# A change to a kernel

A Trainium2 kernel in raw Bass. Each change is traced through the code before it is run; then its result is given, and at the end why.

## The inputs

From the reference program:

~~~python
kernel_name = 'mk_xattn_ffn_d1_seqx_r8_dfa3d9'
~~~

The reference program's inputs, by name, type and shape:

~~~text
x: float32 [8, 256, 128]
ctx_1024: float32 [8, 256, 128]
mask_BxSxS2_ik0: int32 [8, 256, 256]
L0_xattn_wq: float32 [128, 128]
L0_xattn_bq: float32 [128]
L0_xattn_wk: float32 [128, 128]
L0_xattn_bk: float32 [128]
L0_xattn_wv: float32 [128, 128]
L0_xattn_bv: float32 [128]
L0_xattn_wo: float32 [128, 128]
L0_xattn_bo: float32 [128]
L0_ffn_gate_w: float32 [4, 128, 2730]
L0_ffn_gate_b: float32 [4, 2730]
L0_ffn_up_w: float32 [4, 128, 2730]
L0_ffn_up_b: float32 [4, 2730]
L0_ffn_down_w: float32 [4, 2730, 128]
L0_ffn_down_b: float32 [4, 128]
L0_ffn_router_w: float32 [128, 4]
~~~

## The kernel

This version passes the check below. Parts that the changes do not touch are left out, as marked.

~~~python
from contextlib import ExitStack
import math
import concourse.bass as bass
from concourse import mybir
from concourse.alu_op_type import AluOpType as ALU
ACT = mybir.ActivationFunctionType
AX = mybir.AxisListType
F32, F32R, BF16, I32 = mybir.dt.float32, mybir.dt.float32r, mybir.dt.bfloat16, mybir.dt.int32
P = 128
B, S, D = 8, 256, 128
HEADS, DK = 16, 8
QT = S // P
G = 4
HG = HEADS // G
UNITS = QT * G
TOK = B * S
TILES = TOK // P
E, H = 4, 2730
FULL = H // P
TAIL = H - FULL * P
CH = FULL + 1
WRING = 3
TN = 512
TT = TOK // TN
GT = TN // P
STEPS = CH * TT
LAG = 2
UP0 = 64
SCALE = float(DK) ** -0.5
NEG = -3e38
LEAST = -3e38
EPS = 1e-5
C_ID, C_LOQ, C_LOK, C_HEAD, C_GE, C_GT, C_N = 0, P, P + 1, P + 2, P + 6, P + 22, P + 38
TASKS = [("TX", 1, 0), ("QK0", 2, 0), ("QK1", 3, 0), ("OVT1", 3, 2), ("QK2", 4, 2), ("OT", 5, 2), ("WO", 6, 0), ("QK3", 6, 2), ("V", 7, 0), ("OVT0", 7, 2)]
FRONT = ["TX", "QK0", "QK1", "QK2", "QK3", "V"]
POOL_LESS = G // 2
BACK = ["OVT1", "OT", "WO"]
EARLY = 3
TOP_LOGITS, TOP_WEIGHTS = 11, 16
LAST_TASKS = [("X1T0", 0, 0), ("X1T1", 1, 0), ("X1T2", 2, 0), ("XT0", 3, 0), ("OVT1", 3, 2), ("XT1", 4, 2),
              ("OT", 5, 2), ("WO", 6, 0), ("XT2", 6, 2), ("OVT0", 7, 2)]
FRONT_TASKS = ["TX", "QK0", "QK1", "V", "QK2", "QK3"]
def tasks_of(first, last):
    return LAST_TASKS if last else [t for t in TASKS if not (first and t[0] in BACK)]
def tasks_before(b, first):
    return 0 if first else len(TASKS) * b + len(tasks_of(True, False)) - len(TASKS)
def need(engine, sem, value):
    if not isinstance(value, int) or value > 0:
        engine.wait_ge(sem, value)
def program(nc, x, ctxT, mask, wts, bqk, bv, bo, consts, wfull, wtail, dbT, router, wscratch, out):
    ctx = ExitStack()
    with ctx:
        def sb(name, shape, dt=F32):
            return ctx.enter_context(nc.sbuf_tensor(name, shape, dt))
        def sem(name):
            return ctx.enter_context(nc.semaphore(name))
# ... lines 57 to 65 left out
        mv = sb("mv", [P, TILES, 2])
        rstd = sb("rstd", [P, TILES])
        expo = sb("expo", [P, TILES])
        one = sb("one", [P, 1])
        first = sb("first", [P, 1])
# ... lines 71 to 94 left out
        euler = sb("euler", [P, TILES])
        second = sb("second", [P, TILES])
        share = sb("share", [P, TILES])
# ... lines 98 to 108 left out
        wraw = [sb(f"wraw{r}", [P, 3 * P + 2]) for r in range(WRING)]
        whi = [sb(f"whi{r}", [P, 3 * P], F32R) for r in range(WRING)]
        wlo = [sb(f"wlo{r}", [P, 3 * P], F32R) for r in range(WRING)]
        wtraw = sb("wtraw", [P, 2 * P + 2])
        wbias = [sb(f"wbias{r}", [P, 2]) for r in range(WRING)]
# ... lines 114 to 120 left out
        gact, hid = ([f[:, n * TN:(n + 1) * TN] for n in range(2)] for f in flat[2:4])
        hhi = [sb(f"hhi{r}", [P, TN], F32R) for r in range(2)]
        hlo = [sb(f"hlo{r}", [P, TN], F32R) for r in range(2)]
        htail = [sb(f"htail{r}", [P, TN], F32R) for r in range(2)]
        mixed = [flat[t // 2][:, t % 2 * TN:(t % 2 + 1) * TN] for t in range(TT)]
        bank = [ctx.enter_context(nc.psum_tensor(f"bank{n}", [P, TN], F32)) for n in range(8)]
# ... lines 127 to 150 left out
        s_stat2, s_aggr2, s_var2 = sem("stats2_made"), sem("stats2_aggregated"), sem("variance2_made")
        s_rstd2, s_xn2 = sem("rstd2_made"), sem("xn2_made")
        s_xt, s_x1t = sem("last_xn2_transposed"), sem("last_x1_transposed")
        s_xhi, s_xlo = sem("xhi_made"), sem("last_xlo_made")
        s_rt, s_top2, s_rexp = sem("routed"), sem("router_vector_step"), sem("router_exp")
        s_wT, s_wTc, s_wst, s_mixb = sem("mixw_transposed"), sem("mixwT_copied"), sem("mixw_stored"), sem("mixb_loaded")
        s_raw = [sem(f"wraw_loaded{r}") for r in range(WRING)]
        s_rawt = sem("wtail_loaded")
        s_wh, s_w = sem("weights_high_made"), sem("weights_split")
        s_gate, s_up, s_down = sem("gate_done"), sem("up_done"), sem("down_done")
        s_silu, s_h, s_hhi, s_hlo = sem("silu_done"), sem("hidden_made"), sem("hidden_high"), sem("hidden_low")
        s_mix, s_add, s_addlast, s_out = sem("expert_mixed"), sem("acc_updated"), sem("last_acc_updated"), sem("out_stored")
        block = ctx.enter_context(nc.Block())
        def grouped(engine):
            def high_rows(g):
                return engine.tensor_tensor(qkhi[g % 2][:, :, :], qkf[g % 2][:, :, :],
                                            cst[:, C_LOQ:C_LOQ + 2].unsqueeze(2).to_broadcast([P, 2, S]), ALU.mult)
            def packed(slot, g):
                return engine.tensor_tensor(qkpack[slot][:, g, :, :], qkf[g % 2][:, :, :],
                                            qkhi[g % 2][:, :, :].bitcast(F32), ALU.subtract)
            def by_head(slot, g):
                return engine.tensor_tensor(qhead[slot][:, g, :, :],
                                            qkpack[slot][:, g, 0, :].bitcast(F32).unsqueeze(1).to_broadcast([P, HG, S]),
                                            cst[:, C_HEAD:C_HEAD + HG].unsqueeze(2).to_broadcast([P, HG, S]), ALU.mult)
            return high_rows, packed, by_head
        def batches(engine, core):
            core(0, 0, 0, True, False)
            with engine.Fori(0, (B - 2) // 2) as i:
                core(2 * i + 1, 1, i, False, False)
                core(2 * i + 2, 0, i + 1, False, False)
            core(B - 1, 1, (B - 1) // 2, False, True)
        def experts(engine, expert):
            expert(0, True)
            with engine.Fori(1, E) as e:
                expert(e, False)
        @block.sync
        def _(sp):
            by_tile = x.rearrange("(t p) c -> p t c", p=P)
            sp.dma_start(x1[:, 0:QT, :], by_tile[:, 0:QT, :]).then_inc(s_x0, 16)
            sp.dma_start(w4[:, :, :], wts).then_inc(s_w4, 16)
            sp.dma_start(x1[:, QT:2 * QT, :], by_tile[:, QT:2 * QT, :]).then_inc(s_xsecond, 16)
            sp.dma_start(ctx_sb[0][:, :], ctxT[:, 0:S]).then_inc(s_ctx[0], 16)
            sp.dma_start(cst[:, :], consts).then_inc(s_cst, 16)
            sp.dma_start(bqk_sb[:, :, :], bqk).then_inc(s_bqk, 16)
            sp.dma_start(x1[:, 2 * QT:TILES, :], by_tile[:, 2 * QT:TILES, :]).then_inc(s_x, 16)
            sp.dma_start(mask_sb[0][:, :, :], mask[0:S, :].rearrange("(t p) k -> p t k", p=P)).then_inc(s_mask[0], 16)
            sp.dma_start(bv_sb[:, :], bv.partition_broadcast(P)).then_inc(s_bvo, 16)
            sp.dma_start(bo_sb[:, :], bo.partition_broadcast(P)).then_inc(s_bvo, 16)
            def load_batch(b, slot):
                if not isinstance(b, int):
                    sp.wait_ge(s_task, tasks_before(b - 1, False))
                sp.dma_start(ctx_sb[slot][:, :], ctxT[:, bass.ds(b * S, S)]).then_inc(s_ctx[slot], 16)
                need(sp, s_mb, b - 1)
                sp.dma_start(mask_sb[slot][:, :, :],
                             mask[bass.ds(b * S, S), :].rearrange("(t p) k -> p t k", p=P)).then_inc(s_mask[slot], 16)
            load_batch(1, 1)
            sp.dma_start(db_sb[:, :], dbT).then_inc(s_ffnc, 16)
            sp.dma_start(rw[:, :], router).then_inc(s_ffnc, 16)
            with sp.Fori(0, (B - 2) // 2) as i:
                load_batch(2 * i + 2, 0)
                load_batch(2 * i + 3, 1)
            def load_chunk(e, c, r, before):
                need(sp, s_w, before)
                sp.dma_start(wraw[r][:, :], wfull[bass.ds((e * FULL + c) * P, P), :]).then_inc(s_raw[r], 16)
            def load_tail(e):
                need(sp, s_w, CH * e)
                sp.dma_start(wtraw[:, :], wtail[bass.ds(e * P, P), :]).then_inc(s_rawt, 16)
            def load_triple(e, c, head, first):
                for r in range(WRING):
                    if head:
                        load_chunk(e, c + r, r, 0 if first else CH * (e - 1) + FULL - WRING + r + 1)
                    else:
                        load_chunk(e, c + r, r, CH * e + c + r - WRING + 1)
            load_triple(0, 0, True, True)
            load_triple(0, WRING, False, True)
            sp.wait_ge(s_wTc, 1)
            sp.dma_start(wscratch.rearrange("(r p) -> r p", p=P), mixwT[:, :]).then_inc(s_wst, 16)
            sp.wait_ge(s_wst, 16)
            sp.dma_start(mixb[:, :], wscratch.partition_broadcast(P)).then_inc(s_mixb, 16)
            with sp.Fori(2, FULL // WRING) as i:
                load_triple(0, WRING * i, False, True)
            load_tail(0)
            with sp.Fori(1, E) as e:
                load_triple(e, 0, True, False)
                with sp.Fori(1, FULL // WRING) as i:
                    load_triple(e, WRING * i, False, False)
                load_tail(e)
            for t in range(TT):
                if t < TT // 2:
                    sp.wait_ge(s_add, TT * E + t + 1)
                else:
                    sp.wait_ge(s_addlast, t - TT // 2 + 1)
                sp.dma_start(out[:, t * TN:(t + 1) * TN], acc[:, t, :]).then_inc(s_out, 16)
            sp.wait_ge(s_out, 16 * TT)
        @block.gpsimd
        def _(pool):
            pool.memset(expo[:, :], -0.5).then_inc(s_psetup, 1)
            pool.memset(vaug[0][:, :, :, :], 0.0).then_inc(s_psetup, 1)
            pool.wait_ge(s_psetup, 2)
            pool.memset(vaug[0][:, :, :, DK:DK + 1], 1.0).then_inc(s_psetup, 1)
            def reciprocal_deviations(t0, t1, count):
                pool.wait_ge(s_var, count)
                pool.tensor_tensor(rstd[:, t0:t1], mv[:, t0:t1, 1], expo[:, t0:t1], ALU.pow).then_inc(s_rstd, 1)
            reciprocal_deviations(0, QT, 1)
            reciprocal_deviations(QT, 2 * QT, 2)
# ... lines 256 to 261 left out
            def add_bias(b):
                pool.tensor_tensor(x1[:, bass.ds(QT * b, QT), :], x1[:, bass.ds(QT * b, QT), :],
                                   bo_sb[:, :].unsqueeze(1).to_broadcast([P, QT, P]), ALU.add).then_inc(s_xb, 1)
# ... lines 265 to 275 left out
            for r in range(2):
                pool.memset(htail[r][:, :].bitcast(F32), 0.0).then_inc(s_psetup, 1)
            def qheads(b, slot, second):
                names, base = [t[0] for t in tasks_of(second, False)], tasks_before(b - 1, second)
                for g in range(G):
                    pool.wait_ge(s_read, base + names.index(f"QK{g}") + 1)
                    high_rows(g).then_inc(s_qkhi, 1)
                    if g == 0:
                        need(pool, s_sc, UNITS * (b - 1))
                    pool.wait_ge(s_qkhi, G * b + g + 1 - POOL_LESS)
                    packed(slot, g).then_inc(s_pack, 1)
                    pool.wait_ge(s_pack, G * b + g + 1 - POOL_LESS)
                    by_head(slot, g).then_inc(s_qh, 1)
                add_bias(b)
            qheads(1, 1, True)
            with pool.Fori(0, (B - 2) // 2) as i:
                qheads(2 * i + 2, 0, False)
                qheads(2 * i + 3, 1, False)
            pool.wait_ge(s_var2, 1)
            pool.tensor_tensor(rstd[:, 0:EARLY * GT], mv[:, 0:EARLY * GT, 1], expo[:, 0:EARLY * GT], ALU.pow).then_inc(s_rstd2, 1)
            pool.wait_ge(s_rstd2, 1)
            for k in range(EARLY):
                tiles = slice(GT * k, GT * (k + 1))
                pool.tensor_tensor(xn2[:, tiles, :], x1[:, tiles, :], mv[:, tiles, 0:1].to_broadcast([P, GT, P]),
                                   ALU.subtract).then_inc(s_centred, 1)
                pool.wait_ge(s_centred, k + 1)
                pool.tensor_tensor(xn2[:, tiles, :], xn2[:, tiles, :], rstd[:, tiles].unsqueeze(2).to_broadcast([P, GT, P]),
                                   ALU.mult).then_inc(s_xn2, 1)
            def split(raw, hi, lo, bias, count):
                w = hi.shape[-1]
                pool.tensor_tensor(hi[:, :], raw[:, 0:w], one[:, :].to_broadcast([P, w]), ALU.mult).then_inc(s_wh, 1)
                pool.tensor_copy(bias[:, :], raw[:, w:w + 2])
                pool.wait_ge(s_wh, count)
                pool.tensor_tensor(lo[:, :], raw[:, 0:w], hi[:, :].bitcast(F32), ALU.subtract).then_inc(s_w, 1)
            def add_shares(e, tiles=TT):
                for t in range(tiles):
                    pool.wait_ge(s_mix, TT * e + t + 1)
                    pool.tensor_tensor(acc[:, t, :], acc[:, t, :], mixed[t][:, :], ALU.add).then_inc(s_add, 1)
            def expert(e, first):
                def triple(c, head):
                    for r in range(WRING):
                        pool.wait_ge(s_raw[r], 16 * (FULL // WRING * e + (0 if head else c // WRING) + 1))
                        if not head:
                            pool.wait_ge(s_down, STEPS * e + TT * (c + r - WRING) + TT)
                        elif not first:
                            pool.wait_ge(s_down, STEPS * (e - 1) + TT * (FULL - WRING + r) + TT)
                        split(wraw[r], whi[r], wlo[r], wbias[r], CH * e + c + r + 1)
                    if head and first:
                        pool.wait_ge(s_var2, 2)
                        pool.tensor_tensor(rstd[:, EARLY * GT:TILES], mv[:, EARLY * GT:TILES, 1], expo[:, EARLY * GT:TILES],
                                           ALU.pow).then_inc(s_rstd2, 1)
                        pool.wait_ge(s_top2, TOP_LOGITS)
                        pool.tensor_tensor(second[:, :], euler[:, :], share[:, :], ALU.pow).then_inc(s_rexp, 1)
                    if head and not first:
                        add_shares(e - 1)
                triple(0, True)
                with pool.Fori(1, FULL // WRING) as i:
                    for r in range(WRING):
                        pool.wait_ge(s_raw[r], 16 * (FULL // WRING * e + i + 1))
                        pool.wait_ge(s_down, STEPS * e + TT * (WRING * i + r - WRING) + TT)
                        split(wraw[r], whi[r], wlo[r], wbias[r], CH * e + WRING * i + r + 1)
                pool.wait_ge(s_rawt, 16 * (e + 1))
                need(pool, s_down, STEPS * e)
                split(wtraw, wthi, wtlo, wtbias, CH * e + CH)
            experts(pool, expert)
            add_shares(E - 1, TT // 2)
        @block.scalar
        def _(act):
            def read_task(name, b, first, last, count, fb, fslot, bb):
                if name == "TX":
                    act.wait_ge(s_task, count)
                    act.activation(xnT[:, :], misc[:, 0:S], ACT.Copy).then_inc(s_read, 1)
                elif name[:2] == "QK":
                    g = int(name[2])
# ... lines 350 to 364 left out
            def half1(m, parity):
                act.wait_ge(s_pt, 2 * m + 2)
                need(act, s_pv, m - 1)
                act.activation(probT[parity][:, 2:4, :, :], ptb[1][:, :], ACT.Copy).then_inc(s_pt1, 1)
            def exponentials(m, u, half):
                if half == 0:
                    act.wait_ge(s_nt, m + 1)
                    need(act, s_pt, 2 * (m - 1))
                for j in (2 * half, 2 * half + 1):
                    ins = act.activation(prob[u % 2][:, j, :], masked[u % 2][:, j, :],
                                         ACT.Exp, bias=negtop[u % 4][:, j:j + 1], scale=SCALE)
                if half == 1:
                    ins.then_inc(s_exp, 1)
            def copy_ov(count, transposed):
                act.wait_ge(s_pv, count)
                need(act, s_task, transposed)
                act.activation(ov[:, :, :], ovb[:, :], ACT.Copy).then_inc(s_ov, 1)
            def core(b, slot, k, first, last):
                order = tasks_of(first, last)
                base = tasks_before(b, first)
                def run(u, pos):
                    for n, (name, at, where) in enumerate(order):
                        if (at, where) == (u, pos):
                            read_task(name, b, first, last, base + n + 1, b + 1, 1 - slot, b - 1)
# ... lines 389 to 412 left out
            for g in range(G):
                act.wait_ge(s_front, FRONT_TASKS.index(f"QK{g}") + 1)
                if g >= 2:
                    act.wait_ge(s_pack0 if g == 2 else s_pack, 1)
                for n in range(2):
                    ins = act.activation(qkf[g % 2][:, n, :], front_bank[g][:, n * S:(n + 1) * S], ACT.Identity,
# ... lines 419 to 427 left out
            def finish(n):
                if n == 1:
                    read_task("OT", B - 1, False, True, base + 2, 0, 0, B - 1)
                elif n == 2:
                    act.wait_ge(s_x1t, 1)
                    act.activation(acc[:, TT - 1, :], misc[:, :], ACT.Copy).then_inc(s_add, TT)
                elif n == 3:
                    act.wait_ge(s_xt, 1)
                    act.activation(xhi[TT - 1], bank[5][:, :], ACT.Copy).then_inc(s_xhi, 1)
            def high(c, t, step):
                act.wait_ge(s_h, step + 1)
                need(act, s_down, step - 1)
                if c == FULL:
                    act.activation(htail[t % 2][0:TAIL, :], hid[t % 2][0:TAIL, :], ACT.Copy).then_inc(s_hhi, 1)
                else:
                    act.activation(hhi[t % 2][:, :], hid[t % 2][:, :], ACT.Copy).then_inc(s_hhi, 1)
            def step(c, bias, t, number, first, before):
                rows = TAIL if c == FULL else P
                act.wait_ge(s_gate, number + 1)
                act.activation(gact[t % 2][0:rows, :], bank[t % 2][0:rows, :], ACT.Silu,
                               bias=bias[0:rows, 0:1]).then_inc(s_silu, 1)
                if not first:
                    high(before, (t - 1) % TT, number - 1)
            def expert(e, head):
                def chunk(c, c_is, bias, first_chunk):
                    for t in range(TT):
                        if head and first_chunk:
                            finish(t)
                        step(c_is, bias, t, STEPS * e + TT * c + t, head and first_chunk and t == 0,
                             FULL if first_chunk and t == 0 else (c_is if t else 0))
                for r in range(WRING):
                    chunk(r, 0, wbias[r], r == 0)
                with act.Fori(1, FULL // WRING) as i:
                    for r in range(WRING):
                        chunk(WRING * i + r, 0, wbias[r], False)
                chunk(FULL, FULL, wtbias, False)
# ... lines 464 to 466 left out
        def _(dve):
            def statistics(tiles):
                for t in tiles:
                    ins = dve.bn_stats(stat[:, t, :], x1[:, t, :])
                ins.then_inc(s_stat, 1)
            def variances(t0, t1, count):
                dve.wait_ge(s_stat, count - 1)
                for t in range(t0, t1):
                    ins = dve.bn_aggr(mv[:, t, :], stat[:, t, :])
                ins.then_inc(s_stat, 1)
                dve.wait_ge(s_stat, count)
                dve.tensor_scalar(mv[:, t0:t1, 1], mv[:, t0:t1, 1], EPS, None, ALU.add).then_inc(s_var, 1)
            def normalise(b):
                dve.wait_ge(s_rstd, b + 1 if isinstance(b, int) and b < 2 else 3)
                for qt in range(QT):
                    t = QT * b + qt
                    ins = dve.tensor_scalar(xn[:, qt, :], x1[:, bass.ds(t, 1), :], mv[:, bass.ds(t, 1), 0],
                                            rstd[:, bass.ds(t, 1)], ALU.subtract, ALU.mult)
                ins.then_inc(s_xn, 1)
            def bias_mask(b, slot, k):
                dve.wait_ge(s_mask[slot], 16 * (k + 1))
                need(dve, s_sc, UNITS * (b - 1))
                dve.tensor_scalar(maskb[slot][:, :, :], mask_sb[slot][:, :, :], 0.0, NEG, ALU.is_equal, ALU.mult).then_inc(s_mb, 1)
            def values(slot, source):
                return dve.tensor_tensor(vaug[slot][:, :, :, 0:DK],
                                         source[:, 0:S].rearrange("p (t h d) -> p t h d", t=QT, d=DK),
                                         bv_sb[:, :].rearrange("p (h d) -> p h d", d=DK).unsqueeze(1)
                                         .to_broadcast([P, QT, HEADS, DK]), ALU.add)
# ... lines 495 to 523 left out
            def variances2(t0, t1, batches_made):
                dve.wait_ge(s_stat2, batches_made)
                for t in range(t0, t1):
                    ins = dve.bn_aggr(mv[:, t, :], stat[:, t, :])
                ins.then_inc(s_aggr2, 1)
                dve.wait_ge(s_aggr2, 1 if t0 == 0 else 2)
                dve.tensor_scalar(mv[:, t0:t1, 1], mv[:, t0:t1, 1], EPS, None, ALU.add).then_inc(s_var2, 1)
            def core(b, slot, k, first, last):
                order = tasks_of(first, last)
                base = tasks_before(b, first)
                def run(u, pos):
                    for n, (name, at, where) in enumerate(order[:-1]):
                        if (at, where) == (u, pos):
                            read_task(name, base + n + 1, b + 1, 1 - slot, b - 1)
                for u in range(UNITS):
# ... lines 539 to 566 left out
                    if last and u == 1:
                        dve.wait_ge(s_ffnc, 32)
                        dve.tensor_copy(rsplit[:, 0, :], rw[:, :]).then_inc(s_rsplit, 1)
                        dve.wait_ge(s_rsplit, 1)
                        dve.tensor_tensor(rsplit[:, 1, :], rw[:, :], rsplit[:, 0, :].bitcast(F32), ALU.subtract).then_inc(s_rsplit, 1)
                    if u == 4 and not last:
                        bias_mask(b + 1, 1 - slot, k if slot == 0 else k + 1)
                    run(u, 2)
            def half0(m, parity):
                dve.wait_ge(s_pt, 2 * m + 1)
                need(dve, s_pv, m - 1)
                dve.tensor_copy(probT[parity][:, 0:2, :, :], ptb[0][:, :]).then_inc(s_pt0, 1)
# ... lines 579 to 607 left out
            def finish(n):
                if n == 0:
                    read_task("OVT1", base + 1, 0, 0, B - 1)
                elif n == 1:
                    read_task("WO", base + 3, 0, 0, B - 1)
                    variances2(EARLY * GT, TILES, B)
                elif n == 2:
                    dve.wait_ge(s_rstd2, 2)
                    for t in range(EARLY * GT, TILES):
                        ins = dve.tensor_scalar(xn2[:, t, :], x1[:, t, :], mv[:, t, 0:1], rstd[:, t:t + 1],
                                                ALU.subtract, ALU.mult)
                    ins.then_inc(s_xn2, 1)
                elif n == 3:
                    dve.wait_ge(s_xhi, TT)
                    dve.tensor_tensor(xlo[TT - 1], bank[5][:, :], xhi[TT - 1].bitcast(F32), ALU.subtract).then_inc(s_xlo, 1)
                    dve.wait_ge(s_psetup, 8)
                    dve.wait_ge(s_ffnc, 32)
# ... lines 625 to 628 left out
            def top_two(n):
                if n == 4:
                    dve.wait_ge(s_rt, 1)
                    logits = bank[6][:, 0:TILES * 2 * E].rearrange("p (t h e) -> p t e h", h=2, e=E)
                    dve.tensor_reduce(lg[:, :, :], logits, AX.X, ALU.add).then_inc(s_top2, 1)
                elif n == 5:
                    dve.wait_ge(s_top2, 1)
                    dve.tensor_tensor(cge[:, :, :, :], other, own, ALU.is_ge).then_inc(s_top2, 1)
                    dve.tensor_tensor(cgt[:, :, :, :], other, own, ALU.is_gt).then_inc(s_top2, 1)
                elif n == 6:
                    dve.wait_ge(s_top2, 3)
                    dve.tensor_reduce(ltop[:, :], lg[:, :, :], AX.X, ALU.max).then_inc(s_top2, 1)
                    dve.tensor_tensor(cge[:, :, :, :], cge[:, :, :, :], before, ALU.mult).then_inc(s_top2, 1)
                    dve.tensor_tensor(cgt[:, :, :, :], cgt[:, :, :, :], after, ALU.mult).then_inc(s_top2, 1)
                elif n == 7:
                    dve.wait_ge(s_top2, 6)
                    dve.tensor_tensor(cge[:, :, :, :], cge[:, :, :, :], cgt[:, :, :, :], ALU.add).then_inc(s_top2, 1)
                    dve.wait_ge(s_top2, 7)
                    dve.tensor_reduce(rank[:, :, :], cge[:, :, :, :], AX.X, ALU.add).then_inc(s_top2, 1)
                elif n == 8:
                    dve.wait_ge(s_top2, 8)
                    dve.scalar_tensor_tensor(out=lg[:, :, :], in0=rank[:, :, :], scalar=1.5, in1=lg[:, :, :],
                                             op0=ALU.is_lt, op1=ALU.mult).then_inc(s_top2, 1)
                    dve.wait_ge(s_top2, 9)
                    dve.tensor_reduce(wsum[:, :], lg[:, :, :], AX.X, ALU.add).then_inc(s_top2, 1)
                    dve.wait_ge(s_top2, 10)
                    dve.scalar_tensor_tensor(out=share[:, :], in0=ltop[:, :], scalar=-2.0, in1=wsum[:, :],
                                             op0=ALU.mult, op1=ALU.add).then_inc(s_top2, 1)
                elif n == 10:
                    dve.wait_ge(s_rexp, 1)
                    dve.scalar_tensor_tensor(out=wexp[:, :, :], in0=rank[:, :, :], scalar=0.5,
                                             in1=second[:, :].unsqueeze(2).to_broadcast([P, TILES, E]),
                                             op0=ALU.is_lt, op1=ALU.max).then_inc(s_top2, 1)
                    dve.tensor_scalar(wsum[:, :], second[:, :], 1.0, None, ALU.add).then_inc(s_top2, 1)
                    dve.wait_ge(s_top2, 13)
                    dve.reciprocal(share[:, :], wsum[:, :]).then_inc(s_top2, 1)
                    dve.scalar_tensor_tensor(out=rank[:, :, :], in0=rank[:, :, :], scalar=1.5, in1=wexp[:, :, :],
                                             op0=ALU.is_lt, op1=ALU.mult).then_inc(s_top2, 1)
                    dve.wait_ge(s_top2, 15)
                    dve.tensor_tensor(mixw[:, :, :].rearrange("p e t -> p t e"), rank[:, :, :],
                                      share[:, :].unsqueeze(2).to_broadcast([P, TILES, E]), ALU.mult).then_inc(s_top2, 1)
                elif n == 11:
                    dve.wait_ge(s_wT, 1)
                    dve.tensor_copy(mixwT[:, :], bank[3][0:E * TILES, 0:P]).then_inc(s_wTc, 1)
            def low(c, t, step):
                dve.wait_ge(s_hhi, step + 1)
                if c == FULL:
                    dve.tensor_tensor(htail[t % 2][UP0:UP0 + TAIL, :], hid[t % 2][0:TAIL, :],
                                      htail[t % 2][0:TAIL, :].bitcast(F32), ALU.subtract).then_inc(s_hlo, 1)
                else:
                    dve.tensor_tensor(hlo[t % 2][:, :], hid[t % 2][:, :], hhi[t % 2][:, :].bitcast(F32),
                                      ALU.subtract).then_inc(s_hlo, 1)
            def mix(e, t):
                dve.wait_ge(s_down, STEPS * e + TT * FULL + t + 1)
                if t == 0:
                    dve.wait_ge(s_mixb, 16)
                dve.wait_ge(s_add, TT * e + t + 1)
                dve.scalar_tensor_tensor(out=mixed[t][:, :], in0=bank[4 + t][:, :], scalar=db_sb[:, bass.ds(e, 1)],
                                         in1=mixb[:, bass.ds(e * TOK + t * TN, TN)], op0=ALU.add,
                                         op1=ALU.mult).then_inc(s_mix, 1)
            def step(c_is, bias, t, number, ups, first, before):
                need(dve, s_hlo, number - 1)
                dve.wait_ge(s_silu, number + 1)
                if c_is == FULL:
                    dve.scalar_tensor_tensor(out=hid[t % 2][0:TAIL, :], in0=bank[t % 2][UP0:UP0 + TAIL, :],
                                             scalar=bias[UP0:UP0 + TAIL, 1:2],
                                             in1=gact[t % 2][0:TAIL, :], op0=ALU.add, op1=ALU.mult).then_inc(s_h, 1)
                else:
                    dve.wait_ge(s_up, ups)
                    dve.scalar_tensor_tensor(out=hid[t % 2][:, :], in0=bank[2 + t % 2][:, :],
                                             scalar=bias[:, 1:2], in1=gact[t % 2][:, :],
                                             op0=ALU.add, op1=ALU.mult).then_inc(s_h, 1)
                if not first:
                    low(before, (t - 1) % TT, number - 1)
            def expert(e, head):
                def chunk(c, c_is, bias, first_chunk):
                    for t in range(TT):
                        if head and c_is == 0 and isinstance(c, int):
                            finish(TT * c + t)
                            top_two(TT * c + t)
                        step(c_is, bias, t, STEPS * e + TT * c + t, (STEPS - TT) * e + TT * c + t + 1, head and first_chunk and t == 0,
                             FULL if first_chunk and t == 0 else (c_is if t else 0))
                        if first_chunk and not head:
                            mix(e - 1, t)
                for r in range(WRING):
                    chunk(r, 0, wbias[r], r == 0)
                with dve.Fori(1, FULL // WRING) as i:
                    for r in range(WRING):
                        chunk(WRING * i + r, 0, wbias[r], False)
                chunk(FULL, FULL, wtbias, False)
            experts(dve, expert)
            low(FULL, TT - 1, STEPS * E - 1)
            for t in range(TT):
                mix(E - 1, t)
                if t >= TT // 2:
                    dve.wait_ge(s_mix, TT * (E - 1) + t + 1)
                    dve.tensor_tensor(acc[:, t, :], acc[:, t, :], mixed[t][:, :], ALU.add).then_inc(s_addlast, 1)
        @block.tensor
        def _(pe):
            def run_task(name, count, fb, fslot, fk, bb, bslot):
                need(pe, s_read, count - 1)
# ... lines 730 to 745 left out
                elif name[:3] == "OVT":
                    qt = int(name[3])
                    pe.wait_ge(s_ov, QT * (bb + 1 if qt == 0 else bb) + qt + 1)
                    for g in range(G):
                        ins = pe.transpose(misc[:, g * P:(g + 1) * P], ov[:, g, :], ident)
# ... lines 751 to 769 left out
            def score(b, slot, u, first):
                n = UNITS * b + u
                qt, g = u // G, u % G
                if qt == 0:
                    if first:
                        pe.wait_ge(s_qh if g % 2 else s_qh0, g // 2 + 1)
                    else:
                        pe.wait_ge(s_qh, G * b + g + 1 - POOL_LESS)
# ... lines 778 to 783 left out
            def transpose_probs(m, parity):
                pe.wait_ge(s_exp, m + 1)
                for half, copied in ((0, s_pt0), (1, s_pt1)):
                    need(pe, copied, m)
                    for j in range(2):
                        for kt in range(QT):
                            ins = pe.transpose(ptb[half][:, (2 * j + kt) * P:(2 * j + kt + 1) * P],
                                               prob[parity][:, 2 * half + j, kt * P:(kt + 1) * P], ident)
                    ins.then_inc(s_pt, 1)
            def weigh_values(m, slot, u, tiles):
                g = u % G
                pe.wait_ge(s_pt0, m + 1)
                pe.wait_ge(s_pt1, m + 1)
                if g == 0:
                    need(pe, s_ov, tiles)
                for kt in range(QT):
                    for j in range(HG):
                        ins = pe.matmul(ovb[32 * j:32 * j + 32, g * P:(g + 1) * P], vaug[slot][:, kt, HG * g + j, :],
                                        probT[u % 2][:, j, kt, :], start=kt == 0, stop=kt == QT - 1)
                ins.then_inc(s_pv, 1)
            def core(b, slot, k, first, last):
                order = tasks_of(first, last)
                base = tasks_before(b, first)
                fk = k if slot == 0 else k + 1
                def run(u, pos):
                    for n, (name, at, where) in enumerate(order):
                        if (at, where) == (u, pos):
                            run_task(name, base + n + 1, b + 1, 1 - slot, fk, b - 1, 1 - slot)
# ... lines 812 to 826 left out
            def project(n, g, moving):
                return pe.matmul(front_bank[g][:, n * S:(n + 1) * S], wqk[:, n, g, :, :].rearrange("p q c -> p (q c)"),
                                 moving[:, :], start=True, stop=True)
# ... lines 830 to 857 left out
            def last_transposes(dst, source):
                for n in range(GT):
                    ins = pe.transpose(dst[:, n * P:(n + 1) * P], source[:, EARLY * GT + n, :], ident)
                return ins
            def route(tiles):
                for t in tiles:
                    dst, part = bank[6][:, 2 * E * t:2 * E * (t + 1)], slice(t % GT * P, (t % GT + 1) * P)
                    pe.matmul(dst, xhi[t // GT][:, part], rsplit[:, :, :].rearrange("p h e -> p (h e)"), start=True, stop=False)
                    ins = pe.matmul(dst, xlo[t // GT][:, part], rsplit[:, :, :].rearrange("p h e -> p (h e)"), start=False, stop=True)
                return ins
            def finish(n, up):
                if (n, up) == (0, 1):
                    run_task("OVT1", base + 1, 0, 0, 0, B - 1, 1)
                elif (n, up) == (1, 0):
                    run_task("OT", base + 2, 0, 0, 0, B - 1, 1)
                elif (n, up) == (1, 1):
                    run_task("WO", base + 3, 0, 0, 0, B - 1, 1)
                elif (n, up) == (2, 0):
                    pe.wait_ge(s_rsplit, 2)
                    route(range(EARLY * GT // 2))
                elif (n, up) == (2, 1):
                    pe.wait_ge(s_read, base + 3)
                    last_transposes(misc, x1).then_inc(s_x1t, 1)
                elif (n, up) == (3, 0):
                    route(range(EARLY * GT // 2, EARLY * GT * 3 // 4))
                    pe.wait_ge(s_xn2, TT)
                    last_transposes(bank[5], xn2).then_inc(s_xt, 1)
                    route(range(EARLY * GT * 3 // 4, EARLY * GT))
                    pe.wait_ge(s_xlo, 1)
                    route(range(EARLY * GT, TILES)).then_inc(s_rt, 1)
                elif (n, up) == (4, 1):
                    pe.wait_ge(s_top2, 1)
                elif (n, up) == (5, 0):
                    pe.wait_ge(s_add, TT)
                elif (n, up) == (11, 0):
                    pe.wait_ge(s_top2, TOP_WEIGHTS)
                    pe.wait_ge(s_h, 10)
                    pe.transpose(bank[3][0:E * TILES, 0:P], mixw[:, :, :], ident).then_inc(s_wT, 1)
                elif (n, up) == (11, 1):
                    pe.wait_ge(s_wTc, 1)
            def up_products(dst, hi, lo, t):
                pe.matmul(dst, hi, xhi[t], start=True, stop=False)
                pe.matmul(dst, hi, xlo[t], start=False, stop=False)
                return pe.matmul(dst, lo, xhi[t], start=False, stop=True)
            def down(c_is, r, t, number, start, mixed_before):
                pe.wait_ge(s_hlo, number + 1)
                if start:
                    need(pe, s_mix, mixed_before)
                dst = bank[4 + t][:, :]
                if c_is == FULL:
                    pe.matmul(dst, wthi[:, P:2 * P], htail[t % 2][:, :], start=False, stop=False)
                    pe.matmul(dst, wtlo[:, P:2 * P], htail[t % 2][:, :], start=False, stop=True).then_inc(s_down, 1)
                else:
                    hi, lo = whi[r][:, 2 * P:3 * P], wlo[r][:, 2 * P:3 * P]
                    pe.matmul(dst, hi, hhi[t % 2][:, :], start=start, stop=False)
                    pe.matmul(dst, hi, hlo[t % 2][:, :], start=False, stop=False)
                    pe.matmul(dst, lo, hhi[t % 2][:, :], start=False, stop=False).then_inc(s_down, 1)
            def expert(e, head):
                def chunk(c, c_is, r, kind):
                    for t in range(TT):
                        number = STEPS * e + TT * c + t
                        if t == 0:
                            pe.wait_ge(s_w, CH * e + c + 1)
                        need(pe, s_silu, number - 1)
                        if c_is == FULL or kind == 0 and t < 2 and not head:
                            pe.wait_ge(s_h, number - 1)
                        if head and kind < WRING and isinstance(c, int) and c_is == 0:
                            finish(number, 0)
                        if c_is == FULL:
                            up_products(bank[t % 2][:, :], wthi[:, 0:P], wtlo[:, 0:P], t).then_inc(s_gate, 1)
                        else:
                            up_products(bank[t % 2][:, :], whi[r][:, 0:P], wlo[r][:, 0:P], t).then_inc(s_gate, 1)
                            need(pe, s_h, number - 1)
                            if head and kind < WRING and isinstance(c, int):
                                finish(number, 1)
                            up_products(bank[2 + t % 2][:, :], whi[r][:, P:2 * P], wlo[r][:, P:2 * P], t).then_inc(s_up, 1)
                        td = (t - LAG) % TT
                        if t >= LAG:
                            down(c_is, r, td, number - LAG, kind == 0, 0 if head else TT * (e - 1) + td + 1)
                        elif kind == 0:
                            if not head:
                                down(FULL, 0, td, number - LAG, False, 0)
                        else:
                            down(0, (r - 1) % WRING, td, number - LAG, kind == 1, 0 if head else TT * (e - 1) + td + 1)
                for r in range(WRING):
                    chunk(r, 0, r, r)
                with pe.Fori(1, FULL // WRING) as i:
                    for r in range(WRING):
                        chunk(WRING * i + r, 0, r, 2)
                chunk(FULL, FULL, 0, 2)
            experts(pe, expert)
            for t in range(TT - LAG, TT):
                down(FULL, 0, t, STEPS * (E - 1) + TT * FULL + t, False, 0)
def kernel(x, ctx_1024, mask_BxSxS2_ik0, L0_xattn_wq, L0_xattn_bq, L0_xattn_wk, L0_xattn_bk, L0_xattn_wv,
           L0_xattn_bv, L0_xattn_wo, L0_xattn_bo, L0_ffn_gate_w, L0_ffn_gate_b, L0_ffn_up_w, L0_ffn_up_b,
           L0_ffn_down_w, L0_ffn_down_b, L0_ffn_router_w):
    import numpy as np
    import concourse.bacc as bacc
    from concourse.bass_utils import run_bass_kernel_spmd
    a = lambda v: np.asarray(v)
    x, ctxv, mask = a(x), a(ctx_1024), a(mask_BxSxS2_ik0)
    gw, uw, dw = a(L0_ffn_gate_w), a(L0_ffn_up_w), a(L0_ffn_down_w)
    gb, ub = a(L0_ffn_gate_b), a(L0_ffn_up_b)
    cut = FULL * P
    consts = np.zeros((P, C_N), np.float32)
    consts[:, C_ID:C_ID + P] = np.eye(P)
    row = np.arange(P)
    consts[:, C_LOQ] = (row // 32) % 2
    consts[:, C_LOK] = row // 64
    for j in range(HG):
        consts[:, C_HEAD + j] = (row % 32) // DK == j
    earlier = np.tril(np.ones((E, E)), -1)
    consts[:, C_GE:C_GE + E * E] = earlier.reshape(1, -1)
    consts[:, C_GT:C_GT + E * E] = earlier.T.reshape(1, -1)
    wts = np.stack([a(w).T for w in (L0_xattn_wq, L0_xattn_wk, L0_xattn_wv, L0_xattn_wo)], 1)
    bqk = np.stack([np.concatenate([a(b).reshape(G, 32).T] * 4) for b in (L0_xattn_bq, L0_xattn_bk)], 1)
    gate = gw[:, :, :cut].reshape(E, P, FULL, P).transpose(0, 2, 1, 3)
    up = uw[:, :, :cut].reshape(E, P, FULL, P).transpose(0, 2, 1, 3)
    dn = dw[:, :cut].reshape(E, FULL, P, P)
    biases = [b[:, :cut].reshape(E, FULL, P, 1) for b in (gb, ub)]
    wfull = np.concatenate([gate, up, dn] + biases, 3).reshape(E * FULL * P, 3 * P + 2)
    wtail = np.zeros((E, P, 2 * P + 2), np.float32)
    wtail[:, :, 0:TAIL] = gw[:, :, cut:]
    wtail[:, :, UP0:UP0 + TAIL] = uw[:, :, cut:]
    wtail[:, 0:TAIL, P:2 * P] = dw[:, cut:]
    wtail[:, UP0:UP0 + TAIL, P:2 * P] = dw[:, cut:]
    wtail[:, 0:TAIL, 2 * P] = gb[:, cut:]
    wtail[:, UP0:UP0 + TAIL, 2 * P + 1] = ub[:, cut:]
    arrays = {
        "x": x.reshape(TOK, D),
        "ctxT": ctxv.reshape(TOK, D).T,
        "mask": mask.reshape(TOK, S),
        "wts": wts, "bqk": bqk, "bv": a(L0_xattn_bv), "bo": a(L0_xattn_bo), "consts": consts,
        "wfull": wfull, "wtail": wtail.reshape(E * P, 2 * P + 2),
        "dbT": a(L0_ffn_down_b).T, "router": a(L0_ffn_router_w),
    }
    nc = bacc.Bacc("TRN2", target_bir_lowering=False, num_devices=1)
    fed, args = {}, []
    for name, v in arrays.items():
        v = np.ascontiguousarray(v)
        fed[f"in_{name}"] = v
        args.append(nc.dram_tensor(f"in_{name}", v.shape, mybir.dt.from_np(v.dtype), kind="ExternalInput").ap())
    args.append(nc.dram_tensor("mixw_scratch", (E * TOK,), F32, kind="Internal").ap())
    args.append(nc.dram_tensor("outT", (P, TOK), F32, kind="ExternalOutput").ap())
    program(nc, *args)
    r = run_bass_kernel_spmd(nc, [fed], core_ids=[0])
    return r.results[0]["outT"].T.reshape(B, S, D)
~~~

## The check

Each version is built for the chip and then run in the instruction-level simulator with its race detector on. The run must end, and the outputs must be finite and agree with the reference within bounds. A version can fail by a data race, a semaphore race, a deadlock, NaN or inf, wrong values, a read of memory that it has not written, or a refusal by the build. The simulator fills memory that was never written with NaN and refuses most reads of bytes that still belong to an earlier tile.

## Change 1, to the kernel above

~~~diff
--- before.py
+++ after.py
@@ -158,6 +158,7 @@
         s_rawt = sem("wtail_loaded")
         s_wh, s_w = sem("weights_high_made"), sem("weights_split")
         s_gate, s_up, s_down = sem("gate_done"), sem("up_done"), sem("down_done")
+        s_tlo = sem("tail_hidden_low")
         s_silu, s_h, s_hhi, s_hlo = sem("silu_done"), sem("hidden_made"), sem("hidden_high"), sem("hidden_low")
         s_mix, s_add, s_addlast, s_out = sem("expert_mixed"), sem("acc_updated"), sem("last_acc_updated"), sem("out_stored")
         block = ctx.enter_context(nc.Block())
@@ -311,24 +312,22 @@
                 for t in range(tiles):
                     pool.wait_ge(s_mix, TT * e + t + 1)
                     pool.tensor_tensor(acc[:, t, :], acc[:, t, :], mixed[t][:, :], ALU.add).then_inc(s_add, 1)
-            def expert(e, first):
-                def triple(c, head):
-                    for r in range(WRING):
-                        pool.wait_ge(s_raw[r], 16 * (FULL // WRING * e + (0 if head else c // WRING) + 1))
-                        if not head:
-                            pool.wait_ge(s_down, STEPS * e + TT * (c + r - WRING) + TT)
-                        elif not first:
-                            pool.wait_ge(s_down, STEPS * (e - 1) + TT * (FULL - WRING + r) + TT)
-                        split(wraw[r], whi[r], wlo[r], wbias[r], CH * e + c + r + 1)
-                    if head and first:
-                        pool.wait_ge(s_var2, 2)
-                        pool.tensor_tensor(rstd[:, EARLY * GT:TILES], mv[:, EARLY * GT:TILES, 1], expo[:, EARLY * GT:TILES],
-                                           ALU.pow).then_inc(s_rstd2, 1)
-                        pool.wait_ge(s_top2, TOP_LOGITS)
-                        pool.tensor_tensor(second[:, :], euler[:, :], share[:, :], ALU.pow).then_inc(s_rexp, 1)
-                    if head and not first:
-                        add_shares(e - 1)
-                triple(0, True)
+            def head_chunk(e, r, first):
+                pool.wait_ge(s_raw[r], 16 * (FULL // WRING * e + 1))
+                if not first:
+                    pool.wait_ge(s_down, STEPS * (e - 1) + TT * (FULL - WRING + r) + TT)
+                split(wraw[r], whi[r], wlo[r], wbias[r], CH * e + r + 1)
+            def expert(e, first, last):
+                for r in range(1, WRING):
+                    head_chunk(e, r, first)
+                if first:
+                    pool.wait_ge(s_var2, 2)
+                    pool.tensor_tensor(rstd[:, EARLY * GT:TILES], mv[:, EARLY * GT:TILES, 1], expo[:, EARLY * GT:TILES],
+                                       ALU.pow).then_inc(s_rstd2, 1)
+                    pool.wait_ge(s_top2, TOP_LOGITS)
+                    pool.tensor_tensor(second[:, :], euler[:, :], share[:, :], ALU.pow).then_inc(s_rexp, 1)
+                else:
+                    add_shares(e - 1)
                 with pool.Fori(1, FULL // WRING) as i:
                     for r in range(WRING):
                         pool.wait_ge(s_raw[r], 16 * (FULL // WRING * e + i + 1))
@@ -337,7 +336,22 @@
                 pool.wait_ge(s_rawt, 16 * (e + 1))
                 need(pool, s_down, STEPS * e)
                 split(wtraw, wthi, wtlo, wtbias, CH * e + CH)
-            experts(pool, expert)
+                if not last:
+                    head_chunk(e + 1, 0, False)
+                for t in range(TT):
+                    if t == 0:
+                        pool.wait_ge(s_w, CH * e + CH + (0 if last else 1))
+                    else:
+                        pool.wait_ge(s_tlo, TT * e + t)
+                    pool.wait_ge(s_hhi, STEPS * e + TT * FULL + t + 1)
+                    pool.tensor_tensor(htail[t % 2][UP0:UP0 + TAIL, :], hid[t % 2][0:TAIL, :],
+                                       htail[t % 2][0:TAIL, :].bitcast(F32), ALU.subtract).then_inc(s_tlo, 1)
+                pool.wait_ge(s_tlo, TT * e + TT)
+            head_chunk(0, 0, True)
+            expert(0, True, False)
+            with pool.Fori(1, E - 1) as e:
+                expert(e, False, False)
+            expert(E - 1, False, True)
             add_shares(E - 1, TT // 2)
         @block.scalar
         def _(act):
@@ -670,14 +684,10 @@
                 elif n == 11:
                     dve.wait_ge(s_wT, 1)
                     dve.tensor_copy(mixwT[:, :], bank[3][0:E * TILES, 0:P]).then_inc(s_wTc, 1)
-            def low(c, t, step):
+            def low(t, step):
                 dve.wait_ge(s_hhi, step + 1)
-                if c == FULL:
-                    dve.tensor_tensor(htail[t % 2][UP0:UP0 + TAIL, :], hid[t % 2][0:TAIL, :],
-                                      htail[t % 2][0:TAIL, :].bitcast(F32), ALU.subtract).then_inc(s_hlo, 1)
-                else:
-                    dve.tensor_tensor(hlo[t % 2][:, :], hid[t % 2][:, :], hhi[t % 2][:, :].bitcast(F32),
-                                      ALU.subtract).then_inc(s_hlo, 1)
+                dve.tensor_tensor(hlo[t % 2][:, :], hid[t % 2][:, :], hhi[t % 2][:, :].bitcast(F32),
+                                  ALU.subtract).then_inc(s_hlo, 1)
             def mix(e, t):
                 dve.wait_ge(s_down, STEPS * e + TT * FULL + t + 1)
                 if t == 0:
@@ -686,8 +696,14 @@
                 dve.scalar_tensor_tensor(out=mixed[t][:, :], in0=bank[4 + t][:, :], scalar=db_sb[:, bass.ds(e, 1)],
                                          in1=mixb[:, bass.ds(e * TOK + t * TN, TN)], op0=ALU.add,
                                          op1=ALU.mult).then_inc(s_mix, 1)
-            def step(c_is, bias, t, number, ups, first, before):
-                need(dve, s_hlo, number - 1)
+            def step(e, c_is, bias, t, number, ups, first_chunk, first, before):
+                if first_chunk and t < 2:
+                    if not first:
+                        dve.wait_ge(s_tlo, TT * e - TT + t + 3)
+                elif c_is == FULL and t >= 2:
+                    dve.wait_ge(s_tlo, TT * e + t - 1)
+                else:
+                    need(dve, s_hlo, ups - 2)
                 dve.wait_ge(s_silu, number + 1)
                 if c_is == FULL:
                     dve.scalar_tensor_tensor(out=hid[t % 2][0:TAIL, :], in0=bank[t % 2][UP0:UP0 + TAIL, :],
@@ -698,15 +714,15 @@
                     dve.scalar_tensor_tensor(out=hid[t % 2][:, :], in0=bank[2 + t % 2][:, :],
                                              scalar=bias[:, 1:2], in1=gact[t % 2][:, :],
                                              op0=ALU.add, op1=ALU.mult).then_inc(s_h, 1)
-                if not first:
-                    low(before, (t - 1) % TT, number - 1)
+                if before != FULL:
+                    low((t - 1) % TT, number - 1)
             def expert(e, head):
                 def chunk(c, c_is, bias, first_chunk):
                     for t in range(TT):
                         if head and c_is == 0 and isinstance(c, int):
                             finish(TT * c + t)
                             top_two(TT * c + t)
-                        step(c_is, bias, t, STEPS * e + TT * c + t, (STEPS - TT) * e + TT * c + t + 1, head and first_chunk and t == 0,
+                        step(e, c_is, bias, t, STEPS * e + TT * c + t, (STEPS - TT) * e + TT * c + t + 1, first_chunk, head,
                              FULL if first_chunk and t == 0 else (c_is if t else 0))
                         if first_chunk and not head:
                             mix(e - 1, t)
@@ -717,7 +733,6 @@
                         chunk(WRING * i + r, 0, wbias[r], False)
                 chunk(FULL, FULL, wtbias, False)
             experts(dve, expert)
-            low(FULL, TT - 1, STEPS * E - 1)
             for t in range(TT):
                 mix(E - 1, t)
                 if t >= TT // 2:
@@ -899,8 +914,10 @@
                 pe.matmul(dst, hi, xhi[t], start=True, stop=False)
                 pe.matmul(dst, hi, xlo[t], start=False, stop=False)
                 return pe.matmul(dst, lo, xhi[t], start=False, stop=True)
+            def full_step(e, c, t):
+                return (STEPS - TT) * e + TT * c + t
             def down(c_is, r, t, number, start, mixed_before):
-                pe.wait_ge(s_hlo, number + 1)
+                pe.wait_ge(s_tlo if c_is == FULL else s_hlo, number + 1)
                 if start:
                     need(pe, s_mix, mixed_before)
                 dst = bank[4 + t][:, :]
@@ -933,12 +950,12 @@
                             up_products(bank[2 + t % 2][:, :], whi[r][:, P:2 * P], wlo[r][:, P:2 * P], t).then_inc(s_up, 1)
                         td = (t - LAG) % TT
                         if t >= LAG:
-                            down(c_is, r, td, number - LAG, kind == 0, 0 if head else TT * (e - 1) + td + 1)
+                            down(c_is, r, td, TT * e + td if c_is == FULL else full_step(e, c, td), kind == 0, 0 if head else TT * (e - 1) + td + 1)
                         elif kind == 0:
                             if not head:
-                                down(FULL, 0, td, number - LAG, False, 0)
+                                down(FULL, 0, td, TT * e - TT + td, False, 0)
                         else:
-                            down(0, (r - 1) % WRING, td, number - LAG, kind == 1, 0 if head else TT * (e - 1) + td + 1)
+                            down(0, (r - 1) % WRING, td, full_step(e, c - 1, td), kind == 1, 0 if head else TT * (e - 1) + td + 1)
                 for r in range(WRING):
                     chunk(r, 0, r, r)
                 with pe.Fori(1, FULL // WRING) as i:
@@ -947,7 +964,7 @@
                 chunk(FULL, FULL, 0, 2)
             experts(pe, expert)
             for t in range(TT - LAG, TT):
-                down(FULL, 0, t, STEPS * (E - 1) + TT * FULL + t, False, 0)
+                down(FULL, 0, t, TT * (E - 1) + t, False, 0)
 def kernel(x, ctx_1024, mask_BxSxS2_ik0, L0_xattn_wq, L0_xattn_bq, L0_xattn_wk, L0_xattn_bk, L0_xattn_wv,
            L0_xattn_bv, L0_xattn_wo, L0_xattn_bo, L0_ffn_gate_w, L0_ffn_gate_b, L0_ffn_up_w, L0_ffn_up_b,
            L0_ffn_down_w, L0_ffn_down_b, L0_ffn_router_w):
~~~

### Trace

1. Hunks in order.
- New semaphore `s_tlo`.
- Pool: `triple` becomes `head_chunk(e, r, first)`; `expert` splits r = 1, 2 only. Touches `s_raw`, `s_down`, `s_wh`, `s_w`, `whi/wlo/wbias`.
- Pool: after the tail split come `head_chunk(e + 1, 0)` and four subtracts into `htail[t%2][64:106]`, incrementing `s_tlo`. The expert loop is peeled at 0 and E-1.
- DVE `low` loses its tail branch; `s_hlo` counts full steps only.
- DVE `step` chooses between `s_tlo` and `s_hlo` waits before writing `hid`.
- DVE `low` is skipped when `before == FULL`; the trailing `low` is removed.
- PE `down` waits on `s_tlo` or `s_hlo`, with renumbered counts.

Constants: FULL 21, TAIL 42, CH 22, TT 4, STEPS 88, 84 full steps per expert.

2. Split order on Pool. Old: chunks 0..20, tail, next chunk 0. New: `head_chunk(0,0)`, r = 1, 2, loop, tail, `head_chunk(e+1,0)`. The sequence is the same, so the `s_wh` counts hold: tail 22e+22, then `CH*(e+1)+0+1` = 22e+23. `s_raw[0]` needs 16·(7(e+1)+1); SP issues that load after `s_w >= 22e+19`, already met. Its `s_down` wait is 88e+72+4 = 88e+76, the last down of chunk 18, issued in PE chunk 19 at t=1. That needs no `s_tlo`. No cycle here.

3. `s_hlo` numbering. Full step (e,c,t) has index f = 84e+4c+t, and its `low` raises `s_hlo` to f+1. Which lows run? First chunk t=0: `before` = FULL, skipped, which covers both e=0 (no predecessor) and e>0 (predecessor is tail t=3). Tail t=0: `before` = 0, so `low(3, number-1)` for chunk 20 t=3 runs. Tail t=1..3: skipped. That gives 84 per expert. PE waits `full_step(e,c,td)+1`; in the tail chunk at t=0,1, kind 2, it is `full_step(e,20,td)+1` = 84e+83 and 84e+84. Both are reached.

4. DVE writes of `hid`. Full step: `ups - 2` = f-1, the low of step f-2, the last DVE reader of that slot; that low waited on `s_hhi`, so ACT's read is covered too. Tail t=0: ups = 84e+85, wait 84e+83, low of chunk 20 t=2. Tail t=1: wait 84e+84, low of chunk 20 t=3, issued in tail t=0. Tail t=2,3: `s_tlo >= 4e+1`, `4e+2`, Pool's reads for t=0,1. First chunk, e>0, t=0,1: `4e-4+t+3` = 4(e-1)+3 and 4(e-1)+4, Pool's reads for tail t=2,3. First chunk t=2: f-1 = 84e+1, low of t=0. The argument named `first` is now `head`; for e=0, t=0,1 no wait is taken, where the old waits were values -1 and 0, skipped by `need`. Each write sits behind its slot's last readers.

5. Pool's subtract. It reads `hid[0:42]` and `htail[0:42]` after `s_hhi >= 88e+84+t+1`; ACT's `high` waited `s_h`, so both are written. It writes `htail[t%2][64:106]`, which PE last read in the down of step-2; `high` waits `s_down >= step-1` before incrementing `s_hhi`, so that read is finished. ACT's next overwrite of `htail[0:42]` at t+2 waits `s_h`, and DVE's step t+2 waited `s_tlo`. For the next expert it waits a later `s_down`. Rows 42..63 and 106..127 come from the `pool.memset(htail...)`. Operands are all SBUF, so Pool may touch them. The output starts at partition 64 and the inputs at 0; the Trainium skill, "GPSIMD Engine Reference", says core k works on partitions 16k..16k+15 for ordinary compute, and does not say whether the build accepts an output shifted by 64 partitions. This stays an open risk. F32R output from Pool already appears in `split`.

6. PE tail downs. Tail chunk t=2,3: `s_tlo >= 4e+1`, `4e+2`. Next first chunk t=0,1: td = 2,3, `4e-4+td+1` = 4(e-1)+3, +4. Final loop: 12+t+1 = 15, 16, and Pool makes 16 in all. Counts match.

7. Does the new Pool wait at t=3 close a cycle across experts? For e=0 Pool needs `s_hhi >= 88`, the `high` of step 87. ACT issues it inside `step` 88, after `act.wait_ge(s_gate, 89)`. PE step 88 needs `s_w >= 23`, given by the hoisted `head_chunk(1,0)`; `s_silu >= 87`; `s_h >= 87`. All are available, so the gate of step 88 runs, then Silu 88. That Silu writes `gact[0]`; `high(87)` needs `s_h >= 88` (DVE step 87, which needs `s_tlo >= 2`) and `s_down >= 86` (down of tail t=1, in PE step 87, needing `s_tlo >= 2`). Pool t=1 needs `high(85)`, after gate 86, with `s_down >= 84`; met in PE step 85. Pool t=2 needs `high(86)` after gate 87, `s_down >= 85` from PE step 86 needing `s_tlo >= 1`. Every wait resolves forward.

8. DVE step 88 waits `s_tlo >= 3` and `s_up >= 85`; PE's up at 88 precedes its `s_tlo >= 3` wait. DVE then runs `mix(0,0)`, needing `s_down >= 85`, met. Step 89: PE waits `s_silu >= 88`, `s_h >= 88`, gate, up, then `s_tlo >= 4`, which step 7 delivers. `mix(0,2)` needs `s_down >= 87` (PE step 88), `mix(0,3)` 88 (PE step 89). Pool then splits r=1 (`s_down >= 80`) and r=2 (`>= 84`) before `add_shares`. PE chunk 1 needs `s_w >= 24`, given before the adds. No stall.

9. Last expert. Pool t=0 waits `s_w >= 88`, the tail split itself. t=3 needs `s_hhi >= 352`, the `high` of step 351. In the passing kernel the removed `low(FULL, 3, 351)` waited for the same 352, so ACT's lines after its expert loop, which are left out, must issue it. Final `mix(3,t)` waits `s_down`, which follows `s_tlo`, and DVE does nothing with `hid` afterwards. But `hid` is a view of `flat[3]` and `mixed` of `flat[0:2]`, so `mixed` does not overlap it. `add_shares(3, 2)` follows `s_tlo >= 16`, which needs no `s_add`.

10. Semaphore ordering. `s_tlo` has one producer, and Pool waits for each increment before the next, so every value names one instruction. `s_hlo` stays DVE-only. `wbias[0]` overwrite in the hoisted split keeps its old `s_down` guard: the down of chunk 18 t=3 follows DVE's and ACT's bias reads. The middle trips e=1,2 use the same formulas with register e; `head_chunk(e+1,0)` at e=2 waits `s_raw[0] >= 16·22`, the last expert's first load.

11. Weighing. No count mismatch, unordered access or cycle turned up. The riskiest new access is Pool's write to `htail[64:106]` against PE's earlier read, closed by `pool.wait_ge(s_hhi, ...)` through `need(act, s_down, step - 1)`. The remaining exposure is a refusal of the partition-shifted Pool instruction, or extra registers in Pool's loop. The forecast is a pass, with a build refusal as the next most likely outcome.

Verdict before the run: it passes the check (chance of passing: 70 in 100).

### Result

The version passed the check.

## Why change 1 passed

A near version failed with a data race:

~~~text
RaceCondition: Serialization hazard (Pool instruction with Q7 core 4 writing SBUF partitions 64-79 then Pool instruction with Q7 core 0 writing SBUF partitions 64-79): the earlier instruction is Pool instruction #193 and engine Pool is only synchronized with Pool instructions through #191 when the current instruction issues; two Q7 cores both reading, or both writing, the same 16 SBUF partitions at the same time can corrupt data and hang the Pool engine (seen on trn2 hardware). Make the Pool engine wait for the earlier instruction's completion before it issues the current one.
Earlier instruction:
[cut]
~~~

From that version to this one:

~~~diff
--- before.py
+++ after.py
@@ -340,7 +340,12 @@
                     head_chunk(e + 1, 0, False)
                 for t in range(TT):
+                    if t == 0:
+                        pool.wait_ge(s_w, CH * e + CH + (0 if last else 1))
+                    else:
+                        pool.wait_ge(s_tlo, TT * e + t)
                     pool.wait_ge(s_hhi, STEPS * e + TT * FULL + t + 1)
                     pool.tensor_tensor(htail[t % 2][UP0:UP0 + TAIL, :], hid[t % 2][0:TAIL, :],
                                        htail[t % 2][0:TAIL, :].bitcast(F32), ALU.subtract).then_inc(s_tlo, 1)
+                pool.wait_ge(s_tlo, TT * e + TT)
             head_chunk(0, 0, True)
             expert(0, True, False)
~~~

The weak place is the new Pool subtract into `htail[t % 2][UP0:UP0 + TAIL, :]`, which ran on DVE before. Q7 cores count from the operand's start partition, so core 0 writes partitions 64-79 here. In the 128-partition `split` just before it, core 4 writes them.

The deciding rule comes from the message: two cores must not both read, or both write, the same 16 partitions at once. The Trainium skill, "GPSIMD Engine Reference", adds that consecutive Pool instructions are no barrier between cores.

The near version lacked `pool.wait_ge(s_w, CH * e + CH + (0 if last else 1))`. Its earlier instruction, #193, is likely the `lo` subtract of `split`. Synchronisation through #191 fits the `hi` multiply awaited on `s_wh`, with the bias copy between them. The wait (23 for e = 0, 88 for the last expert) is met by that subtract's own increment.

`pool.wait_ge(s_tlo, TT * e + TT)` guards the reverse pair, against the next `split` or `add_shares`. Removing it alone, or only the `s_tlo` waits inside the loop, is not run. The hazard is real on trn2, and the simulator pass settles nothing about the chip.

The trace in hindsight. The cause was partly missed: steps 3 to 8 closed counts and cycles correctly, but no step tested the Q7 core overlap. Step 5 saw the 64-partition shift only as a possible refusal, which the pass settles. Steps 9 and 10 listed the deciding `s_w` and `s_tlo` waits without their purpose, and step 11 ranked PE's read of `htail` riskiest.

One phrase is false. Step 5, "PE last read in the down of step-2", holds for t = 2, 3 only; for t = 0, 1 the last read is the previous expert's tail down, none for e = 0. Step 9 rested on left-out ACT lines for `s_hhi` 352.

To carry over. When an instruction whose output starts at a different partition from its inputs moves onto Pool, work out which Q7 core touches each 16 partitions in it and in its Pool neighbours. Check for a completion wait before and after it, even where the tensors differ.
